# A change to a kernel

A Trainium2 kernel in raw Bass. Each change is traced through the code before it is run; then its result is given, and at the end why.

## The inputs

From the reference program:

~~~python
kernel_name = 'mk_prb_d1_jaxref_r8_3bb996'
_drawn_inputs = setup_inputs
def setup_inputs(seed: int=0):
    np.random.seed(seed)
    _w = jnp.asarray
    def _L0_attn_setup():
        import jax, jax.numpy as jnp
        import numpy as np
        H = 8
        LN_EPS = 1e-05
        key = jax.random.key(seed)
        ks = jax.random.split(key, 4)
        B, S, D = (4, 256, 128)
        x = jax.random.normal(ks[0], (B, S, D), dtype=jnp.float32)
        sc = 1.0 / np.sqrt(D)
        Wq = jax.random.normal(ks[1], (D, D), dtype=jnp.float32) * sc
        Wk = jax.random.normal(ks[2], (D, D), dtype=jnp.float32) * sc
        Wv = jax.random.normal(ks[3], (D, D * H), dtype=jnp.float32) * sc
        return {'x': x, 'Wq': Wq, 'bq': jnp.zeros((D,), jnp.float32), 'Wk': Wk, 'bk': jnp.zeros((D,), jnp.float32), 'Wv': Wv, 'bv': jnp.zeros((D * H,), jnp.float32), 'gamma': jnp.ones((D,), jnp.float32), 'beta': jnp.zeros((D,), jnp.float32)}
    _L0_attn_in = _L0_attn_setup()
    def _L0_ffn_setup():
        import jax, jax.numpy as jnp
        import numpy as np
        key = jax.random.key(seed)
        k_x, k_W, k_b, k_ids, k_w = jax.random.split(key, 5)
        N_ADAPTERS, D_OUT, D_IN = (32, 128, 128)
        B, S = (2, 256)
        K = 8
        x = jax.random.normal(k_x, (B, S, D_IN), dtype=jnp.float32)
        W = jax.random.normal(k_W, (N_ADAPTERS, D_OUT, D_IN), dtype=jnp.float32)
        b = jax.random.normal(k_b, (N_ADAPTERS, D_OUT), dtype=jnp.float32)
        ids = jax.random.randint(k_ids, (K,), 0, N_ADAPTERS, dtype=jnp.int64)
        weights = jax.random.uniform(k_w, (K,), dtype=jnp.float32)
        return {'x': x, 'W': W, 'b': b, 'ids': ids, 'weights': weights}
    _L0_ffn_in = _L0_ffn_setup()
    _d = {'L0_attn_x': _L0_attn_in['x'], 'L0_attn_Wq': _L0_attn_in['Wq'], 'L0_attn_bq': _L0_attn_in['bq'], 'L0_attn_Wk': _L0_attn_in['Wk'], 'L0_attn_bk': _L0_attn_in['bk'], 'L0_attn_Wv': _L0_attn_in['Wv'], 'L0_attn_bv': _L0_attn_in['bv'], 'L0_attn_gamma': _L0_attn_in['gamma'], 'L0_attn_beta': _L0_attn_in['beta'], 'L0_ffn_W': _L0_ffn_in['W'], 'L0_ffn_b': _L0_ffn_in['b'], 'L0_ffn_ids': _L0_ffn_in['ids'], 'L0_ffn_weights': _L0_ffn_in['weights']}
    _x0 = _d['L0_attn_x']
    _d['L0_attn_x'] = jax.random.normal(jax.random.fold_in(jax.random.key(seed), 1), (16, 256, 128), dtype=_x0.dtype)
    del _x0
    return _d
def setup_inputs(seed=0):
    import zlib
    import numpy as np
    out = dict(_drawn_inputs(seed))
    spreads = {'L0_attn_bq': (0.0, 0.8),
     'L0_attn_bk': (0.0, 0.8),
     'L0_attn_bv': (0.0, 0.493),
     'L0_attn_gamma': (1.0, 0.6),
     'L0_attn_beta': (0.0, 0.546)}
    factors = {}
    for name, (base, spread) in spreads.items():
        noise = np.random.default_rng([zlib.crc32(name.encode()), seed]).standard_normal(out[name].shape)
        drawn = base * np.exp(spread * noise) if base else spread * noise
        out[name] = jnp.asarray(drawn.astype(out[name].dtype))
    for name, factor in factors.items():
        out[name] = (out[name] * factor).astype(out[name].dtype)
    return out
~~~

## The kernel

This version passes the check below. Parts that the changes do not touch are left out, as marked.

~~~python
from contextlib import ExitStack
import concourse.bass as bass
from concourse import mybir
F32 = mybir.dt.float32
BF16 = mybir.dt.bfloat16
I32 = mybir.dt.int32
ALU = mybir.AluOpType
ACT = mybir.ActivationFunctionType
AX = mybir.AxisListType
P = 128
EPS = 1e-5
LEAD_PROJ, LEAD_VALUES = 4, 1
FIRST_SCORES, LEAD_SCORES = 10, 14
STACKS, TOKENS, VALUES, PARTS = 5, 7, 6, 4
EARLY_Z, MIDDLE_Z, EARLY_SPLIT, EARLY_QK = 2, 4, 1, 4
def build(nc, x, Wq, bq, Wk, bk, Wv, bv, gamma, beta, W, b, ids, weights, out):
    B, S, D = x.shape
    HG = Wv.shape[1]
    H = HG // D
    DK = D // H
    G = D // H
    K = ids.shape[0]
    N_AD = W.shape[0]
    TT = S // P
    NT = B * TT
    C = D // G
    A = S // C
    STACK = 6 * DK
    ROWS = STACK + 2
    HALF = H // 2
    SCALE = float(DK) ** -0.5
    assert D == P and A == 32 and G * C == D and HALF * A == P
    PAIRS = [(0, 3), (1, 4), (2, 5), (1, 3), (2, 4), (2, 3)]
    COPIES = 2 * len(PAIRS)
    x_tiles = x.rearrange("b (t p) d -> p (b t) d", p=P)
    out_tiles = out.rearrange("b (t p) d -> p (b t) d", p=P)
    with ExitStack() as ctx:
        def sb(name, shape, dt=F32):
            return ctx.enter_context(nc.sbuf_tensor(name, shape, dt))
        def ps(name, shape, dt=F32):
            return ctx.enter_context(nc.psum_tensor(name, shape, dt))
        def sem(name):
            return ctx.enter_context(nc.semaphore(name))
# ... lines 44 to 104 left out
        ROOTS = 2 * 5 * TT
# ... lines 106 to 110 left out
        def qk_bank(n):
            return vy_ps if n < EARLY_QK and n % 2 else qk_ps
        x_loaded = [sem(f"x_loaded{i}") for i in range(5)]
        ids_loaded, which_loaded, qk_loaded, wv_loaded = sem("ids_loaded"), sem("which_loaded"), sem("qk_loaded"), sem("wv_loaded")
# ... lines 115 to 123 left out
        bias_in_psum, vbias_ready = sem("bias_in_psum"), sem("vbias_ready")
        mixed_in_psum, mixed_in_sbuf = sem("mixed_in_psum"), sem("mixed_in_sbuf")
        value_weights_ready, out_bias_ready = sem("value_weights_ready"), sem("out_bias_ready")
        centered_ready = sem("centered_ready")
        z_early, z_middle, z_late = sem("z_early"), sem("z_middle"), sem("z_late")
        zt_in_psum, zt_in_sbuf = sem("zt_in_psum"), sem("zt_in_sbuf")
        qk_in_psum, qk_in_sbuf = sem("qk_in_psum"), sem("qk_in_sbuf")
        split_early, split_late = sem("split_early"), sem("split_late")
        stack_loaded = [sem(f"stack_loaded{i}") for i in range(STACKS)]
        rows_loaded = [sem(f"rows_loaded{i}") for i in range(STACKS)]
        max_scores, max_done = sem("max_scores"), sem("max_done")
        nmax_in_psum, high_ready, low_ready = sem("nmax_in_psum"), sem("high_ready"), sem("low_ready")
        exp_scores, exp_done, out_in_psum = sem("exp_scores"), sem("exp_done"), sem("out_in_psum")
        vy_in_psum, values_ready, adapters_ready = sem("vy_in_psum"), sem("values_ready"), sem("adapters_ready")
        att_ready, rden_ready, normed_ready = sem("att_ready"), sem("rden_ready"), sem("normed_ready")
        summed_ready, result_ready = sem("summed_ready"), sem("result_ready")
        stored = [sem(f"stored{i}") for i in range(2)]
        def release(engine, semaphore, value):
            if value > 0:
                engine.wait_ge(semaphore, value)
        def z_done(engine, n):
            if n < EARLY_Z:
                engine.wait_ge(z_early, TT * (n + 1))
            elif n < MIDDLE_Z:
                engine.wait_ge(z_middle, TT * (n + 1 - EARLY_Z))
            else:
                engine.wait_ge(z_late, TT * (n + 1 - MIDDLE_Z))
        def split_done(engine, n, step):
            if n < EARLY_SPLIT:
                engine.wait_ge(split_early, 4 * n + step + 1)
            else:
                engine.wait_ge(split_late, 3 * (n - EARLY_SPLIT) + step)
        def copied(engine, n):
            if n >= 0:
                engine.wait_ge(stack_loaded[n % STACKS], 16 * COPIES * (n // STACKS + 1))
        def copy_parts(engine, n, part):
            side = 0 if part < 3 else 1
            for group, pair in enumerate(PAIRS):
                if pair[side] == part:
                    engine.dma_start(stack[DK * group:DK * (group + 1), n % STACKS, side, :, :].rearrange("k h s -> k (h s)"),
                                     parts[:, n % PARTS, part, :]).then_inc(stack_loaded[n % STACKS], 16)
        def rows_done(engine, n):
            if n >= 0:
                engine.wait_ge(rows_loaded[n % STACKS], 32 * (n // STACKS + 1))
        STATS = [(0, TT), (TT, 2 * TT), (2 * TT, 5 * TT), (5 * TT, 10 * TT), (10 * TT, NT)]
        ROOT_GROUPS = 3
        def group_of(n):
            return max(g for g, (lo, hi) in enumerate(STATS) if lo <= n * TT)
        def scores_before(t):
            return min(B * H, t + 1 + LEAD_SCORES, FIRST_SCORES + 3 * (t + 1) // 2)
        def ahead(t):
            return range(scores_before(t - 1) if t else FIRST_SCORES, scores_before(t)) if t < B * H else range(0)
        def last_scored(t):
            return [n for n in range(1, B) if H * n + H - 1 in ahead(t)] if 0 <= t < B * H else []
        def load_adapters(engine, lo, hi):
            engine.wait_ge(which_loaded, 16)
            for k in range(lo, hi):
                which = engine.value_load(ids_sb[0:1, k:k + 1], min_val=0, max_val=N_AD - 1)
                engine.dma_start(wsel[:, k, :], W[bass.ds(which, 1)].rearrange("n o i -> o (n i)"))\
                      .then_inc(adapters_loaded, 16)
        block = ctx.enter_context(nc.Block())
        @block.sync
        def _(sp):
            def load_tokens(part):
                lo, hi = STATS[part]
                sp.dma_start(x_sb[:, lo:hi, :], x_tiles[:, lo:hi, :]).then_inc(x_loaded[part], 16)
            def copy(n, *which):
                if n < B:
                    release(sp, exp_scores, (n - STACKS + 1) * H)
                    for part in which:
                        if part in (2, 3):
                            sp.wait_ge(qk_in_sbuf, 2 * n + part - 1)
                        else:
                            split_done(sp, n, 2 if part in (1, 4) else 3)
                        copy_parts(sp, n, part)
            def write_rows(n):
                s = n % STACKS
                sp.wait_ge(high_ready, n + 1)
                sp.dma_start(stack[STACK:STACK + 1, s, 0, :, :].rearrange("r h s -> r (h s)"),
                             nmax_high[:, n % 2, :]).then_inc(rows_loaded[s], 16)
                sp.wait_ge(low_ready, n + 1)
                sp.dma_start(stack[STACK + 1:ROWS, s, 0, :, :].rearrange("r h s -> r (h s)"),
                             nmax_low[:, n % 2, :]).then_inc(rows_loaded[s], 16)
            def store(n):
                if 0 <= n:
                    sp.wait_ge(result_ready, n + 1)
                    sp.dma_start(out_tiles[:, n * TT:(n + 1) * TT, :], result[:, n % 2, :, :])\
                      .then_inc(stored[n % 2], 16)
            load_tokens(0)
            sp.dma_start(wq_sb[:, :], Wq).then_inc(qk_loaded, 16)
            sp.dma_start(wk_sb[:, :], Wk).then_inc(qk_loaded, 16)
            load_tokens(1)
            for side, bias in enumerate((bq, bk)):
                sp.dma_start(bqk_col[:, side:side + 1], bias.rearrange("(p a) -> p a", a=1)).then_inc(bias_loaded, 16)
            load_tokens(2)
            sp.dma_start(wv_sb[:, :], Wv).then_inc(wv_loaded, 16)
            load_adapters(sp, 0, 5)
            copy(0, 2, 1, 0)
            load_adapters(sp, 6, 7)
            load_tokens(3)
            sp.wait_ge(ones_set, 1)
            sp.dma_start(stack[STACK:ROWS, :, 1, :, :].rearrange("r s h n -> r s (h n)"), ones_bf[:, :])\
              .then_inc(ones_rows, 16)
            copy(1, 2, 3)
            copy(1, 1, 4, 0, 5)
            copy(2, 2, 3)
            load_tokens(4)
            write_rows(0)
            copy(2, 1, 4, 0, 5)
            for i in range(0, B + 1):
                copy(i + LEAD_PROJ - 1, 2, 3)
                store(i - 1)
                if i + 1 < B:
                    write_rows(i + 1)
                copy(i + LEAD_PROJ - 1, 1, 4, 0, 5)
            for q in stored:
                sp.wait_ge(q, 16 * B // 2)
        @block.gpsimd
        def _(pool):
            pool.memset(ident[:, :], 0.0).then_inc(pool_setup, 1)
            pool.memset(zeros[:, :], 0.0).then_inc(pool_setup, 1)
            pool.wait_ge(pool_setup, 2)
            pool.affine_select(out=ident[:, :], in_=ident[:, :], compare_op=ALU.not_equal, fill=1.0, base=0,
                               pattern=[[-1, P]], channel_multiplier=1).then_inc(ident_ready, 1)
            pool.wait_ge(ident_ready, 1)
            pool.tensor_copy(ident_bf[:, :], ident[:, :]).then_inc(ident_ready, 1)
            pool.tensor_copy(to_rows[:, :].rearrange("p (k h) -> p k h", k=DK),
                             ident[:, :].rearrange("p (h k) -> p k h", k=DK)).then_inc(order_ready, 1)
            pool.memset(ones_bf[:, :].bitcast(F32), 1.0 + 0.0019378662109375).then_inc(ones_set, 1)
            pool.memset(values[:, :, :, :, G:2 * G], 1.0).then_inc(pool_setup, 1)
            def diagonals():
                pool.wait_ge(mix_loaded, 32)
                pool.tensor_tensor(mix_ident[:, :, :], ident[:, :].rearrange("p (a d) -> p a d", a=1).to_broadcast([P, K, P]),
                                   mix_all[:, :].rearrange("p (k a) -> p k a", a=1).to_broadcast([P, K, P]), ALU.mult)\
                    .then_inc(diagonals_ready, 1)
            def sum_in_halves(summand, totals, semaphore):
                for done, total in enumerate(totals):
                    half = total.shape[2]
                    if done:
                        pool.wait_ge(semaphore, done)
                    pool.tensor_tensor(total, summand[:, :, 0:half], summand[:, :, half:2 * half], ALU.add)\
                        .then_inc(semaphore, 1)
                    summand = total
            def value_weights():
                pool.wait_ge(wv_loaded, 16)
                sum_in_halves(wv_sb[:, :].rearrange("p (n j) -> p n j", j=H),
                              (wv_four[:, :, :], wv_two[:, :, :], wv_sum[:, :].rearrange("p (n a) -> p n a", a=1)), wv_summed)
            def value_biases():
                pool.wait_ge(bv_loaded, 16)
                sum_in_halves(bv_sb[:, :].rearrange("p (n j) -> p n j", n=1),
                              tuple(v[:, :].rearrange("p (n j) -> p n j", n=1) for v in (bv_four, bv_two, bv_sum)), bv_summed)
                pool.wait_ge(bv_summed, 3)
                pool.tensor_scalar(bv_diag[:, :], ident[:, :], bv_sum[:, :], None, ALU.mult)
                pool.wait_ge(bias_loaded, 48)
                pool.tensor_scalar(beta_bc[:, :], ident_bf[:, :], 0.0, beta_col[:, :], ALU.mult, ALU.add)
                pool.tensor_scalar(mix_rows[:, :], ident_bf[0:K, :], 0.0, mix_col[:, :], ALU.mult, ALU.add)\
                    .then_inc(vbias_ready, 1)
            def normalize(n):
                if MIDDLE_Z <= n < B:
                    pool.wait_ge(rstd_ready, 1 + group_of(n))
                    release(pool, zt_in_psum, n - 3)
                    for t in range(TT):
                        tile = n * TT + t
                        pool.tensor_scalar(z[:, n % 4, t, :], x_sb[:, tile, :], mean_var[:, tile * 2:tile * 2 + 1],
                                           rstd[:, 1, tile:tile + 1], ALU.subtract, ALU.mult).then_inc(z_late, 1)
            def split(n):
                if EARLY_SPLIT <= n < B:
                    done = 3 * (n - EARLY_SPLIT)
                    qk_n, rest_n = qk32[:, n % PARTS, :, :], rest[:, n % 2, :, :]
                    low, middle, high = parts[:, n % PARTS, 0:6:5, :], parts[:, n % PARTS, 1:5:3, :], parts[:, n % PARTS, 2:4, :]
                    pool.wait_ge(qk_in_sbuf, 2 * n + 2)
                    pool.tensor_tensor(rest_n, qk_n, high, ALU.subtract).then_inc(split_late, 1)
                    pool.wait_ge(split_late, done + 1)
                    pool.tensor_copy(middle, rest_n).then_inc(split_late, 1)
                    pool.wait_ge(split_late, done + 2)
                    pool.tensor_tensor(low, rest_n, middle, ALU.subtract).then_inc(split_late, 1)
            def divide(n):
                if 0 <= n < B:
                    pool.wait_ge(rden_ready, n + 1)
                    pool.tensor_tensor(
                        normed[:, n % 2, :, :].rearrange("p t (c g) -> p (t c) g", g=G),
                        att[:, n % 2, :, :, 0:G].rearrange("p t c g -> p (t c) g"),
                        rden[:, n % 2, :, :].rearrange("p t (c a) -> p (t c) a", a=1).to_broadcast([P, TT * C, G]),
                        ALU.mult).then_inc(normed_ready, 1)
                    pool.wait_ge(normed_ready, n + 1)
                    pool.wait_ge(summed_ready, n + 1)
                    release(pool, stored[n % 2], 16 * (n // 2))
                    pool.tensor_tensor(result[:, n % 2, :, :].rearrange("p t d -> p (t d)"),
                                       normed[:, n % 2, :, :].rearrange("p t d -> p (t d)"),
                                       summed[:, n % 2, :, :].rearrange("p t d -> p (t d)"), ALU.add)\
                        .then_inc(result_ready, 1)
            def add_tokens(n):
                if 0 <= n < B:
                    pool.wait_ge(adapters_ready, TT * (n + 1))
                    release(pool, result_ready, n - 1)
                    pool.tensor_tensor(summed[:, n % 2, :, :].rearrange("p t d -> p (t d)"),
                                       adapters[:, n % VALUES, :, :].rearrange("p t d -> p (t d)"),
                                       x_flat[:, n * TT * D:(n + 1) * TT * D], ALU.add).then_inc(summed_ready, 1)
            def output_bias():
                pool.wait_ge(mixed_in_sbuf, 3)
                for t in range(TT):
                    last = pool.tensor_tensor(
                        out_bias[:, t, :].rearrange("p (c g) -> p c g", g=G),
                        adapter_bias[:, :].rearrange("p (c g) -> p c g", g=G),
                        value_bias[:, t:t + 1, :].to_broadcast([P, C, G]), ALU.add)
                last.then_inc(out_bias_ready, 1)
            steps = [0]
            def reciprocal_roots(group):
                lo, hi = STATS[group]
                v, y, h, t = var_in[:, :, lo:hi], rstd[:, :, lo:hi], minus_half[:, :, lo:hi], step[:, :, lo:hi]
                def link(ins):
                    steps[0] += 1
                    ins.then_inc(newton_done, 1)
                    pool.wait_ge(newton_done, steps[0])
                pool.wait_ge(seed_ready, group - ROOT_GROUPS + 1)
                pool.tensor_scalar(h, v, -0.5, None, ALU.mult)
                for last in (False, False, True):
                    link(pool.tensor_tensor(t, y, y, ALU.mult))
                    link(pool.tensor_tensor(t, t, h, ALU.mult))
                    link(pool.tensor_scalar(t, t, 1.5, None, ALU.add))
                    if last:
                        pool.tensor_tensor(y, y, t, ALU.mult).then_inc(rstd_ready, 1)
                        pool.wait_ge(rstd_ready, group + 1)
                    else:
                        link(pool.tensor_tensor(y, y, t, ALU.mult))
                link(pool.tensor_tensor(t[:, 1, :], v[:, 1, :], y[:, 1, :], ALU.mult))
                pool.tensor_tensor(ratio[:, lo:hi], t[:, 1, :], y[:, 0, :], ALU.mult).then_inc(ratio_ready, 1)
            pool.wait_ge(z_early, TT)
            diagonals()
            pool.wait_ge(ids_loaded, 16)
            pool.indirect_dma_start(bsel[:, :], None, b, bass.IndirectOffsetOnAxis(ap=ids_col[:, 0:1], axis=0))\
                .then_inc(abias_loaded, 16)
            pool.wait_ge(z_early, TT * EARLY_Z)
            value_weights()
            value_biases()
            split(1)
            normalize(4)
            split(2)
            output_bias()
            reciprocal_roots(ROOT_GROUPS)
            for i in range(0, B + 1):
                divide(i - 1)
                split(i + LEAD_PROJ - 1)
                add_tokens(i)
                if i == 4:
                    reciprocal_roots(ROOT_GROUPS + 1)
                normalize(i + LEAD_PROJ + 1)
        @block.scalar
        def _(act):
            act.dma_start(beta_col[:, :], beta.rearrange("(p a) -> p a", a=1)).then_inc(bias_loaded, 16)
            act.dma_start(gamma_col[:, :], gamma.rearrange("(p a) -> p a", a=1)).then_inc(qk_loaded, 16)
            act.dma_start(ids_sb[:, :], ids.rearrange("(a k) -> a k", a=1)).then_inc(which_loaded, 16)
            act.wait_ge(ones_ready, 1)
            nc.scalar.activation(warm[:, 0:1], ones[:, 0:1], ACT.Sqrt)
            act.dma_start(mix_all[:, :], weights.rearrange("(a k) -> a k", a=1).to_broadcast([P, K]))\
               .then_inc(mix_loaded, 16)
            act.dma_start(ids_col[:, :], ids.rearrange("(k a) -> k a", a=1)).then_inc(ids_loaded, 16)
            def roots(group):
                lo, hi = STATS[group]
                act.wait_ge(var_ready, 2 * group + 2)
                nc.scalar.activation(std0_ps[:, :, lo:hi], var_ps[:, :, lo:hi], ACT.Sqrt).then_inc(std_ready, 1)
            def weights_in_order():
                act.wait_ge(qk_loaded, 48)
                for w, scaled in ((wq_sb, wqg), (wk_sb, wkg)):
                    nc.scalar.activation(scaled[:, :].rearrange("p (k h) -> p k h", k=DK),
                                         w[:, :].rearrange("p (h k) -> p k h", k=DK), ACT.Copy, scale=gamma_col[:, :])\
                        .then_inc(weights_ready, 1)
            def negated_means(group):
                lo, hi = STATS[group]
                nc.scalar.activation(neg_mean[:, lo:hi], mean_var[:, :].rearrange("p (n a) -> p n a", a=2)[:, lo:hi, 0],
                                     ACT.Copy, scale=-1.0).then_inc(centered_ready, 1)
            def normalize(n):
                m = n - EARLY_Z
                act.wait_ge(rstd_ready, 1 + group_of(n))
                act.wait_ge(centered_ready, 1 + m)
                for t in range(TT):
                    tile = n * TT + t
                    last = nc.scalar.activation(centered[:, m % 2, t, :], x_sb[:, tile, :], ACT.Identity,
                                                bias=neg_mean[:, tile:tile + 1])
                last.then_inc(centered_ready, 1)
                act.wait_ge(centered_ready, 2 + m)
                for t in range(TT):
                    tile = n * TT + t
                    nc.scalar.activation(z[:, n % 4, t, :], centered[:, m % 2, t, :], ACT.Copy,
                                         scale=rstd[:, 1, tile:tile + 1]).then_inc(z_middle, 1)
            def mixed():
                act.wait_ge(mixed_in_psum, 2)
                nc.scalar.activation(w_vy[:, D:2 * D], adapt_ps, ACT.Copy).then_inc(mixed_in_sbuf, 1)
            def mixed_biases():
                nc.scalar.activation(adapter_bias[:, :], abias_ps, ACT.Copy).then_inc(mixed_in_sbuf, 1)
                for t in range(TT):
                    for j in range(HALF):
                        q, head = slice(A * j, A * j + A), (t * HALF + j) * G
                        last = nc.scalar.activation(value_bias[q, t, :], vbias_ps[q, head:head + G], ACT.Copy)
                last.then_inc(mixed_in_sbuf, 1)
            def exponential(n, u):
                if 0 <= n < B:
                    act.wait_ge(exp_scores, n * H + u + 1)
                    if u % HALF == 0:
                        release(act, out_in_psum, 2 * n + u // HALF - 1)
                    nc.scalar.activation(probs[:, u, :, :], exp_ps[u % 2][:, :, :], ACT.Exp, scale=SCALE)\
                        .then_inc(exp_done, 1)
            def tokens(n):
                if n < B:
                    act.wait_ge(zt_in_psum, n + 1)
                    release(act, vy_in_psum, n - TOKENS + 1)
                    nc.scalar.activation(zt_sb[:, n % TOKENS, :], zt_ps[:, 0:S], ACT.Copy).then_inc(zt_in_sbuf, 1)
            def queries_keys(n, side):
                if n < B:
                    if side == 0:
                        act.wait_ge(qk_in_psum, n + 1)
                        copied(act, n - PARTS)
                        if n == 0:
                            act.wait_ge(bias_ready, 1)
                    bias = bias_qk[:, side:side + 1]
                    made = qk_bank(n)[:, side, :]
                    if n >= EARLY_SPLIT:
                        nc.scalar.activation(qk32[:, n % PARTS, side, :], made, ACT.Identity, bias=bias)
                    nc.scalar.activation(parts[:, n % PARTS, 2 + side, :], made, ACT.Identity, bias=bias)\
                        .then_inc(qk_in_sbuf, 1)
            def maxima(n):
                if 0 <= n < B:
                    act.wait_ge(nmax_in_psum, n + 1)
                    rows_done(act, n - 2)
                    nc.scalar.activation(nmax_high[:, n % 2, :], nmax_ps, ACT.Copy).then_inc(high_ready, 1)
            def value_columns(n):
                if 0 <= n < B:
                    act.wait_ge(vy_in_psum, n + 1)
                    release(act, out_in_psum, 2 * (n - VALUES) + 2)
                    if n == 0:
                        act.wait_ge(pool_setup, 3)
                    for t in range(TT):
                        last = nc.scalar.activation(values[:, n % VALUES, t, :, 0:G],
                                                    vy_ps[:, t, 0:D].rearrange("p (h g) -> p h g", g=G), ACT.Copy)
                    last.then_inc(values_ready, 1)
            roots(0)
            weights_in_order()
            act.dma_start(mix_col[:, :], weights.rearrange("(k a) -> k a", a=1)).then_inc(mix_loaded, 16)
            load_adapters(act, 5, 6)
            tokens(0)
            act.dma_start(bv_sb[:, :], bv.rearrange("(n j) -> n j", j=H)).then_inc(bv_loaded, 16)
            roots(1)
            queries_keys(0, 0)
            queries_keys(0, 1)
            act.wait_ge(qk_in_sbuf, 2)
            copy_parts(act, 0, 3)
            tokens(1)
            split_done(act, 0, 2)
            copy_parts(act, 0, 4)
            split_done(act, 0, 3)
            copy_parts(act, 0, 5)
            queries_keys(1, 0)
            queries_keys(1, 1)
            load_adapters(act, 7, K)
            roots(2)
            negated_means(2)
            normalize(2)
            normalize(3)
            nc.scalar.activation(warm[:, 1:2], ones[:, 0:1], ACT.Exp)
            tokens(2)
            tokens(3)
            queries_keys(2, 0)
            queries_keys(2, 1)
            maxima(0)
            mixed()
            queries_keys(3, 0)
            queries_keys(3, 1)
            mixed_biases()
            for i in range(0, B + 1):
                for u in range(H):
                    exponential(i, u)
                    if u == 2:
                        tokens(i + LEAD_PROJ)
                    for n in last_scored(i * H + u - 1):
                        maxima(n)
                    if (i, u) == (0, 1):
                        value_columns(0)
                    if u == 3:
                        value_columns(i + LEAD_VALUES)
                    if u >= 6:
                        queries_keys(i + LEAD_PROJ, u - 6)
        @block.vector
        def _(dve):
            done = [0]
            def link(ins):
                done[0] += 1
                ins.then_inc(dve_setup, 1)
                dve.wait_ge(dve_setup, done[0])
            mv = mean_var[:, :].rearrange("p (n a) -> p n a", a=2)
            def tile_statistics(lo, hi):
                for n in range(lo, hi):
                    last = nc.vector.bn_stats(bn[:, n, :], x_sb[:, n, :])
                link(last)
                for n in range(lo, hi):
                    last = nc.vector.bn_aggr(mv[:, n, :], bn[:, n, :])
                link(last)
            def variances(group):
                lo, hi = STATS[group]
                made = var_ps if group < ROOT_GROUPS else var_in
                nc.vector.tensor_scalar(made[:, 0, lo:hi], mv[:, lo:hi, 1], EPS, None, ALU.add).then_inc(var_ready, 1)
                nc.vector.tensor_scalar(made[:, 1, lo:hi], mv[:, lo:hi, 1], 1.0 + EPS, EPS * EPS,
                                        ALU.mult, ALU.add).then_inc(var_ready, 1)
            def deviations(group):
                lo, hi = STATS[group]
                v, s0, s1 = (a[:, :, lo:hi] for a in (var_ps, std0_ps, std_ps))
                r0, h1 = rstd0[:, :, lo:hi], half_std[:, :, lo:hi]
                dve.wait_ge(std_ready, group + 1)
                link(nc.vector.reciprocal(r0, s0))
                link(nc.vector.scalar_tensor_tensor(h1, v, 0.5, r0, ALU.mult, ALU.mult))
                link(nc.vector.scalar_tensor_tensor(s1, s0, 0.5, h1, ALU.mult, ALU.add))
                nc.vector.reciprocal(rstd[:, :, lo:hi], s1).then_inc(rstd_ready, 1)
                dve.wait_ge(rstd_ready, group + 1)
            def seeds(group):
                lo, hi = STATS[group]
                dve.wait_ge(var_ready, 2 * group + 2)
                link(nc.vector.tensor_scalar(rstd[:, :, lo:hi].bitcast(I32), var_in[:, :, lo:hi].bitcast(I32), 1, None,
                                             ALU.logical_shift_right))
                nc.vector.tensor_scalar(rstd[:, :, lo:hi].bitcast(I32), rstd[:, :, lo:hi].bitcast(I32), -1, 0x5f3759df,
                                        ALU.mult, ALU.add).then_inc(seed_ready, 1)
            def ratios():
                hi = STATS[ROOT_GROUPS][0]
                link(nc.vector.tensor_tensor(ratio[:, 0:hi], std_ps[:, 1, 0:hi], rstd[:, 0, 0:hi], ALU.mult))
            def normalize(n):
                for t in range(TT):
                    tile = n * TT + t
                    nc.vector.tensor_scalar(z[:, n % 4, t, :], x_sb[:, tile, :], mean_var[:, tile * 2:tile * 2 + 1],
                                            rstd[:, 1, tile:tile + 1], ALU.subtract, ALU.mult).then_inc(z_early, 1)
            def split(n):
                low, middle, high = parts[:, n, 0:6:5, :], parts[:, n, 1:5:3, :], parts[:, n, 2:4, :]
                dve.wait_ge(qk_in_sbuf, 2 * n + 2)
                for side in range(2):
                    nc.vector.scalar_tensor_tensor(rest_ps[:, side, :], qk_bank(n)[:, side, :], bias_qk[:, side:side + 1],
                                                   parts[:, n, 2 + side, :], ALU.add, ALU.subtract).then_inc(split_early, 1)
                dve.wait_ge(split_early, 4 * n + 2)
                nc.vector.tensor_copy(middle, rest_ps[:, :, :]).then_inc(split_early, 1)
                dve.wait_ge(split_early, 4 * n + 3)
                nc.vector.tensor_tensor(low, rest_ps[:, :, :], middle, ALU.subtract).then_inc(split_early, 1)
            def bias_in_order_of_heads():
                dve.wait_ge(bias_heads_in_psum, 1)
                nc.vector.tensor_tensor(bias_heads[:, :], bias_heads_ps, bqk_col[:, :], ALU.add)\
                    .then_inc(bias_heads_ready, 1)
            def biases():
                dve.wait_ge(bias_in_psum, 1)
                nc.vector.tensor_copy(bias_qk[:, :], bias_ps).then_inc(bias_ready, 1)
            def value_weights():
                dve.wait_ge(wv_summed, 3)
                nc.vector.tensor_scalar(w_vy[:, 0:D], wv_sum[:, :], gamma_col[:, :], None, ALU.mult)\
                    .then_inc(value_weights_ready, 1)
            def maximum(m):
                n, u = m // H, m % H
                if u == 0:
                    release(dve, nmax_in_psum, n - 1)
                dve.wait_ge(max_scores, m + 1)
                nc.vector.tensor_reduce(nmax[:, n % 2, u * TT:(u + 1) * TT], max_ps[u % 2][:, :, :], AX.X,
                                        ALU.max, negate=True).then_inc(max_done, 1)
            def maxima_low(n):
                dve.wait_ge(high_ready, n + 1)
                rows_done(dve, n - 2)
                nc.vector.tensor_tensor(nmax_low[:, n % 2, :], nmax_ps, nmax_high[:, n % 2, :], ALU.subtract)\
                    .then_inc(low_ready, 1)
            def mixture(n):
                if 0 <= n < B:
                    if n == 0:
                        dve.wait_ge(out_bias_ready, 1)
                    group = group_of(n)
                    if group >= ROOT_GROUPS and STATS[group][0] == n * TT:
                        dve.wait_ge(ratio_ready, group - ROOT_GROUPS + 1)
                    dve.wait_ge(values_ready, n + 1)
                    release(dve, summed_ready, n - VALUES + 1)
                    for t in range(TT):
                        tile = n * TT + t
                        nc.vector.scalar_tensor_tensor(adapters[:, n % VALUES, t, :], vy_ps[:, t, D:2 * D],
                                                       ratio[:, tile:tile + 1], out_bias[:, t, :],
                                                       ALU.mult, ALU.add).then_inc(adapters_ready, 1)
            def attended(n):
                if 0 <= n < B:
                    dve.wait_ge(out_in_psum, 2 * n + 2)
                    release(dve, normed_ready, n - 1)
                    nc.vector.transpose(att[:, n % 2, :, :, :].rearrange("p t c g -> p (t c) g"),
                                        out_ps[:, :].rearrange("p (t a c) -> p t c a", t=TT, c=C))\
                        .then_inc(att_ready, 1)
            def denominators(n):
                if 0 <= n < B:
                    dve.wait_ge(att_ready, n + 1)
                    nc.vector.reciprocal(rden[:, n % 2, :, :], att[:, n % 2, :, :, G]).then_inc(rden_ready, 1)
            nc.vector.memset(ones[:, :], 1.0).then_inc(ones_ready, 1)
            dve.wait_ge(x_loaded[0], 16)
            tile_statistics(*STATS[0])
            variances(0)
            deviations(0)
            normalize(0)
            dve.wait_ge(bias_loaded, 48)
            bias_in_order_of_heads()
            dve.wait_ge(x_loaded[1], 16)
            tile_statistics(*STATS[1])
            variances(1)
            biases()
            deviations(1)
            normalize(1)
            split(0)
            dve.wait_ge(x_loaded[2], 16)
            tile_statistics(*STATS[2])
            variances(2)
            deviations(2)
            ratios()
            for m in range(H):
                maximum(m)
            value_weights()
            dve.wait_ge(x_loaded[3], 16)
            tile_statistics(STATS[3][0], STATS[3][0] + 4)
            maxima_low(0)
            tile_statistics(STATS[3][0] + 4, STATS[3][1])
            variances(3)
            seeds(3)
            for m in range(H, FIRST_SCORES):
                maximum(m)
            for i in range(0, B + 1):
                for u in range(H):
                    for m in ahead(i * H + u):
                        maximum(m)
                    for n in last_scored(i * H + u - 2):
                        maxima_low(n)
                    if u == 1:
                        attended(i - 1)
                        denominators(i - 1)
                    if (i, u) == (0, 2):
                        mixture(0)
                    if u == 5:
                        mixture(i + LEAD_VALUES)
                    if i in (1, 2, 3) and u == 6:
                        lo = STATS[4][0] + 4 * (i - 1)
                        if i == 1:
                            dve.wait_ge(x_loaded[4], 16)
                        tile_statistics(lo, lo + 4)
                        if i == 3:
                            variances(4)
                            seeds(4)
        @block.tensor
        def _(pe):
            issued = {"zt": 0, "nmax": 0}
            pe.wait_ge(ident_ready, 2)
            def keep_warm(count):
                for _ in range(count):
                    nc.tensor.matmul(max_ps[1][:, :, :].rearrange("p t s -> p (t s)"), ident_bf[:, :], zeros[:, :].bitcast(BF16), start=True, stop=True,
                                     skip_group_check=True)
            def bias_in_order_of_heads():
                pe.wait_ge(qk_loaded, 48)
                pe.wait_ge(bias_loaded, 48)
                nc.tensor.matmul(bias_heads_ps[:, 0:1], wq_sb[:, :], beta_col[:, :], start=True, stop=True)
                nc.tensor.matmul(bias_heads_ps[:, 1:2], wk_sb[:, :], beta_col[:, :], start=True, stop=True)\
                    .then_inc(bias_heads_in_psum, 1)
            def biases():
                pe.wait_ge(order_ready, 1)
                pe.wait_ge(bias_heads_ready, 1)
                nc.tensor.matmul(bias_ps, to_rows[:, :], bias_heads[:, :], start=True, stop=True).then_inc(bias_in_psum, 1)
            def mixed_biases():
                pe.wait_ge(abias_loaded, 16)
                pe.wait_ge(vbias_ready, 1)
                nc.tensor.matmul(abias_ps, mix_rows[:, :], bsel[:, :], start=True, stop=True)
                pe.wait_ge(wv_summed, 3)
                nc.tensor.matmul(vbias_ps, beta_bc[:, :], wv_sum[:, :], start=True, stop=False)
                nc.tensor.matmul(vbias_ps, ones[:, :], bv_diag[:, :], start=False, stop=True).then_inc(mixed_in_psum, 1)
            def mixing(lo, hi):
                if lo == 0:
                    pe.wait_ge(diagonals_ready, 1)
                    pe.wait_ge(adapters_loaded, 16 * K)
                for k in range(lo, hi):
                    last = nc.tensor.matmul(adapt_ps, wsel[:, k, :], mix_ident[:, k, :],
                                            start=(k == 0), stop=(k == K - 1))
                if hi == K:
                    last.then_inc(mixed_in_psum, 1)
            def score(m):
                n, u = m // H, m % H
                s = n % STACKS
                if u == 0:
                    copied(pe, n)
                release(pe, max_done, m - 1)
                for t in range(TT):
                    last = nc.tensor.matmul(max_ps[u % 2][:, t, :], stack[0:STACK, s, 0, u, t * P:(t + 1) * P],
                                            stack[0:STACK, s, 1, u, :], start=True, stop=True)
                last.then_inc(max_scores, 1)
            def shifted(n, u):
                if 0 <= n < B:
                    s = n % STACKS
                    if u == 0:
                        rows_done(pe, n)
                        if n == 0:
                            pe.wait_ge(ones_rows, 16)
                    release(pe, exp_done, n * H + u - 1)
                    for t in range(TT):
                        last = nc.tensor.matmul(exp_ps[u % 2][:, t, :], stack[:, s, 1, u, t * P:(t + 1) * P],
                                                stack[:, s, 0, u, :], start=True, stop=True)
                    last.then_inc(exp_scores, 1)
            def product(n, group):
                if 0 <= n < B:
                    pe.wait_ge(exp_done, n * H + (group + 1) * HALF)
                    if group == 0:
                        if n == 0:
                            pe.wait_ge(mixed_in_sbuf, 3)
                        pe.wait_ge(values_ready, n + 1)
                        release(pe, att_ready, n)
                    for t in range(TT):
                        for j in range(HALF):
                            u = group * HALF + j
                            last = nc.tensor.matmul(out_ps[j * A:(j + 1) * A, group * S:(group + 1) * S],
                                                    values[:, n % VALUES, t, u, :], probs[:, u, t, :],
                                                    start=(t == 0), stop=(t == TT - 1), skip_group_check=True)
                    last.then_inc(out_in_psum, 1)
            def transposes(n):
                if n < B:
                    z_done(pe, n)
                    release(pe, zt_in_sbuf, issued["zt"])
                    release(pe, low_ready, issued["nmax"])
                    for t in range(TT):
                        last = nc.tensor.transpose(zt_ps[:, t * P:(t + 1) * P], z[:, n % 4, t, :], ident[:, :])
                    last.then_inc(zt_in_psum, 1)
                    issued["zt"] += 1
            def maxima(n):
                pe.wait_ge(max_done, n * H + H)
                release(pe, zt_in_sbuf, issued["zt"])
                release(pe, low_ready, issued["nmax"])
                nc.tensor.transpose(nmax_ps, nmax[:, n % 2, :], ident[:, :]).then_inc(nmax_in_psum, 1)
                issued["nmax"] += 1
            def queries_keys(n):
                if n < B:
                    pe.wait_ge(zt_in_sbuf, n + 1)
                    if n == 0:
                        pe.wait_ge(weights_ready, 2)
                    if n == 2:
                        split_done(pe, 0, 1)
                    release(pe, qk_in_sbuf, 2 * (n - 1) if n <= EARLY_QK else 2 * n)
                    for side, w in enumerate((wqg, wkg)):
                        last = nc.tensor.matmul(qk_bank(n)[:, side, :], w[:, :], zt_sb[:, n % TOKENS, :],
                                                start=True, stop=True)
                    last.then_inc(qk_in_psum, 1)
            def values_adapters(n):
                if 0 <= n < B:
                    if n == 0:
                        pe.wait_ge(value_weights_ready, 1)
                        pe.wait_ge(mixed_in_sbuf, 1)
                        pe.wait_ge(qk_in_sbuf, 2 * EARLY_QK)
                    pe.wait_ge(zt_in_sbuf, n + 1)
                    release(pe, adapters_ready, n * TT)
                    for t in range(TT):
                        last = nc.tensor.matmul(vy_ps[:, t, :], zt_sb[:, n % TOKENS, t * P:(t + 1) * P], w_vy[:, :],
                                                start=True, stop=True)
                    last.then_inc(vy_in_psum, 1)
            keep_warm(8)
            bias_in_order_of_heads()
            keep_warm(2)
            transposes(0)
            biases()
            queries_keys(0)
            keep_warm(2)
            transposes(1)
            keep_warm(2)
            queries_keys(1)
            keep_warm(4)
            for m in range(3):
                score(m)
            mixed_biases()
            score(3)
            mixing(0, 2)
            score(4)
            transposes(2)
            score(5)
            mixing(2, 4)
            transposes(3)
            score(6)
            queries_keys(2)
            score(7)
            mixing(4, K)
            maxima(0)
            queries_keys(3)
            for m in range(H, FIRST_SCORES):
                score(m)
            for i in range(0, B + 1):
                for u in range(H):
                    for m in ahead(i * H + u):
                        score(m)
                    for n in last_scored(i * H + u - 2):
                        maxima(n)
                    shifted(i, u)
                    if (i, u) == (0, 0):
                        values_adapters(0)
                    if u == 1:
                        product(i - 1, 1)
                    if u == 2:
                        transposes(i + LEAD_PROJ)
                    if u == 3:
                        values_adapters(i + LEAD_VALUES)
                    if u == 5:
                        queries_keys(i + LEAD_PROJ)
                    if u == 6:
                        product(i, 0)
    return nc
_INS = ['L0_attn_x', 'L0_attn_Wq', 'L0_attn_bq', 'L0_attn_Wk', 'L0_attn_bk', 'L0_attn_Wv', 'L0_attn_bv',
        'L0_attn_gamma', 'L0_attn_beta', 'L0_ffn_W', 'L0_ffn_b', 'L0_ffn_ids', 'L0_ffn_weights']
_OUTS = [((16, 256, 128), 'float32')]
def kernel(**inputs):
    import numpy as _np
    import concourse.bacc as _bacc
    from concourse import mybir as _mybir
    from concourse.bass_utils import run_bass_kernel_spmd as _run
    nc = _bacc.Bacc("TRN2", target_bir_lowering=False, num_devices=1)
    arrays, args = {}, []
    for name in _INS:
        a = _np.ascontiguousarray(inputs[name])
        arrays[f"in_{name}_dram"] = a
        args.append(nc.dram_tensor(f"in_{name}_dram", a.shape, _mybir.dt.from_np(a.dtype), kind="ExternalInput").ap())
    for i, (shape, dtype) in enumerate(_OUTS):
        dt = _mybir.dt.from_np(_np.dtype(dtype))
        args.append(nc.dram_tensor(f"out_{i}_dram", shape, dt, kind="ExternalOutput").ap())
    build(nc, *args)
    r = _run(nc, [arrays], core_ids=[0])
    return r.results[0]["out_0_dram"]
~~~

## The check

Each version is built for the chip and then run in the instruction-level simulator with its race detector on. The run must end, and the outputs must be finite and agree with the reference within bounds. A version can fail by a data race, a semaphore race, a deadlock, NaN or inf, wrong values, a read of memory that it has not written, or a refusal by the build. The simulator fills memory that was never written with NaN and refuses most reads of bytes that still belong to an earlier tile. The race detector takes semaphore waits and drains, with what follows from them, as order. Queue order serves between TensorE's matmuls and transposes, except in the row-tile case below; on another engine it does not order a compute instruction's write after an earlier compute instruction's read, whatever the distance. It also counts as data races, when nothing orders them, two engines on one PSUM bank and 32-partition quadrant, reads included; two matmuls from different row tiles of one tiling mode into one bank and quadrant; and two Pool instructions in which different Q7 cores both read or both write the same 16 partitions, the cores being counted from each operand's start partition. A wait on an engine's compute instruction covers its earlier compute instructions. Most reads of SBUF or PSUM bytes last written under another tensor's name are refused, padding included.

## Change 1, to the kernel above

~~~diff
--- before.py
+++ after.py
@@ -170,7 +170,7 @@
         def group_of(n):
             return max(g for g, (lo, hi) in enumerate(STATS) if lo <= n * TT)
         def scores_before(t):
-            return min(B * H, t + 1 + LEAD_SCORES, FIRST_SCORES + 3 * (t + 1) // 2)
+            return min(B * H, t + 1 + LEAD_SCORES, FIRST_SCORES + 5 * (t + 1) // 4)
         def ahead(t):
             return range(scores_before(t - 1) if t else FIRST_SCORES, scores_before(t)) if t < B * H else range(0)
         def last_scored(t):
@@ -220,11 +220,11 @@
             load_adapters(sp, 0, 5)
             copy(0, 2, 1, 0)
             load_adapters(sp, 6, 7)
-            load_tokens(3)
             sp.wait_ge(ones_set, 1)
             sp.dma_start(stack[STACK:ROWS, :, 1, :, :].rearrange("r s h n -> r s (h n)"), ones_bf[:, :])\
               .then_inc(ones_rows, 16)
             copy(1, 2, 3)
+            load_tokens(3)
             copy(1, 1, 4, 0, 5)
             copy(2, 2, 3)
             load_tokens(4)
@@ -360,13 +360,12 @@
             normalize(4)
             split(2)
             output_bias()
-            reciprocal_roots(ROOT_GROUPS)
             for i in range(0, B + 1):
                 divide(i - 1)
                 split(i + LEAD_PROJ - 1)
                 add_tokens(i)
-                if i == 4:
-                    reciprocal_roots(ROOT_GROUPS + 1)
+                if i in (0, 4):
+                    reciprocal_roots(ROOT_GROUPS + i // 4)
                 normalize(i + LEAD_PROJ + 1)
         @block.scalar
         def _(act):
@@ -486,22 +485,20 @@
             queries_keys(2, 1)
             maxima(0)
             mixed()
-            queries_keys(3, 0)
-            queries_keys(3, 1)
             mixed_biases()
             for i in range(0, B + 1):
                 for u in range(H):
                     exponential(i, u)
-                    if u == 2:
-                        tokens(i + LEAD_PROJ)
                     for n in last_scored(i * H + u - 1):
                         maxima(n)
-                    if (i, u) == (0, 1):
+                    if (i, u) == (0, 2):
                         value_columns(0)
                     if u == 3:
                         value_columns(i + LEAD_VALUES)
-                    if u >= 6:
-                        queries_keys(i + LEAD_PROJ, u - 6)
+                    if u == 4:
+                        tokens(i + LEAD_PROJ)
+                    if u < 2:
+                        queries_keys(i + LEAD_PROJ - 1, u)
         @block.vector
         def _(dve):
             done = [0]
@@ -632,9 +629,6 @@
             dve.wait_ge(x_loaded[3], 16)
             tile_statistics(STATS[3][0], STATS[3][0] + 4)
             maxima_low(0)
-            tile_statistics(STATS[3][0] + 4, STATS[3][1])
-            variances(3)
-            seeds(3)
             for m in range(H, FIRST_SCORES):
                 maximum(m)
             for i in range(0, B + 1):
@@ -643,13 +637,19 @@
                         maximum(m)
                     for n in last_scored(i * H + u - 2):
                         maxima_low(n)
-                    if u == 1:
+                    if u == 2:
                         attended(i - 1)
                         denominators(i - 1)
                     if (i, u) == (0, 2):
                         mixture(0)
-                    if u == 5:
+                    if u == 4:
                         mixture(i + LEAD_VALUES)
+                    if (i, u) == (0, 3):
+                        tile_statistics(STATS[3][0] + 4, STATS[3][0] + 7)
+                    if (i, u) == (0, 5):
+                        tile_statistics(STATS[3][0] + 7, STATS[3][1])
+                        variances(3)
+                        seeds(3)
                     if i in (1, 2, 3) and u == 6:
                         lo = STATS[4][0] + 4 * (i - 1)
                         if i == 1:
@@ -794,7 +794,6 @@
             score(7)
             mixing(4, K)
             maxima(0)
-            queries_keys(3)
             for m in range(H, FIRST_SCORES):
                 score(m)
             for i in range(0, B + 1):
@@ -805,17 +804,19 @@
                         maxima(n)
                     shifted(i, u)
                     if (i, u) == (0, 0):
+                        queries_keys(3)
+                    if (i, u) == (0, 1):
                         values_adapters(0)
                     if u == 1:
                         product(i - 1, 1)
                     if u == 2:
+                        values_adapters(i + LEAD_VALUES)
+                    if u == 4:
                         transposes(i + LEAD_PROJ)
-                    if u == 3:
-                        values_adapters(i + LEAD_VALUES)
-                    if u == 5:
-                        queries_keys(i + LEAD_PROJ)
                     if u == 6:
                         product(i, 0)
+                    if u == 7:
+                        queries_keys(i + LEAD_PROJ)
     return nc
 _INS = ['L0_attn_x', 'L0_attn_Wq', 'L0_attn_bq', 'L0_attn_Wk', 'L0_attn_bk', 'L0_attn_Wv', 'L0_attn_bv',
         'L0_attn_gamma', 'L0_attn_beta', 'L0_ffn_W', 'L0_ffn_b', 'L0_ffn_ids', 'L0_ffn_weights']
~~~

### Trace

**Step 1. Hunks in order.**
- `scores_before`: the slope drops from 3/2 to 5/4. This touches `ahead`, `last_scored` and their users on PE, ACT and DVE.
- Sync: `load_tokens(3)` (`x_sb`, `x_loaded[3]`) moves behind `copy(1, 2, 3)`.
- Pool: `reciprocal_roots(3)` moves from before the loop to i = 0, after `add_tokens(0)`.
- ACT: `queries_keys(3, ·)` leaves the prologue, and `queries_keys(i+3, u)` now runs at u = 0, 1. `tokens(i+4)` moves from u = 2, ahead of the `maxima` loop, to u = 4, behind it. `value_columns(0)` moves to (0,2).
- DVE: group 3's remaining statistics move to (0,3) and (0,5). `attended` and `denominators` move to u = 2, `mixture(i+1)` to u = 4.
- PE: `queries_keys(3)` goes to (0,0), `values_adapters(0)` to (0,1), `values_adapters(i+1)` to u = 2, `transposes(i+4)` to u = 4, `queries_keys(i+4)` to u = 7.

**Step 2. The score schedule.** B = 16, H = 8, TT = 2. `scores_before(t)` = min(128, t+15, 10 + 5(t+1)//4). Values: t=0: 11, t=1: 12, t=2: 13, t=3: 15, t=4: 16, t=5: 17, t=7: 20, t=10: min(25, 10+13) = 23, t=11: min(26, 10+15) = 25, t=16: 31, t=17: 32. The sequence never falls, so each score is issued once. The last scores of the batches are:
- n=1, m=15: `ahead(4)` = {15}.
- n=2, m=23: `ahead(11)` = {23, 24}.
- n=3, m=31: `ahead(17)` = {31}.
- Later, `ahead(t)` = {t+14}, so m = 8n+7 falls at t = 8n-7, u = 1.

ACT handles batch n one t later, PE and DVE two t later.

**Step 3. Does late `load_tokens(3)` starve DVE?** `copy(1, 2, 3)` waits for `qk_in_sbuf` 3 and 4, from ACT's prologue `queries_keys(1, ·)`. Those need PE `queries_keys(1)` and z from `normalize(1)` on DVE, which precedes `dve.wait_ge(x_loaded[3], 16)`. No cycle forms. The statistics pieces are tiles 10–13, 14–16 and 17–19, which cover (10, 20), each closed by `link`. `variances(3)` follows them.

**Step 4. Entry to the loop around `vy_ps`.** Can `queries_keys(3)` overwrite a live bank? It waits for `qk_in_sbuf >= 4`, the end of ACT's reads of batch 1 there. ACT then reads batch 3 at (0,0) and (0,1). `values_adapters(0)` on PE at (0,1) waits for `qk_in_sbuf >= 8`. ACT gets there through `exponential(0,1)`, whose `shifted(0,1)` is issued earlier in the same PE trip. No cycle, and the reads are over before the overwrite.

`values_adapters(1)` at (0,2) waits for `adapters_ready >= 2`. This needs DVE `mixture(0)` at (0,2), then `values_ready` 1 from ACT `value_columns(0)` at (0,2), then `exponential(0,2)`. `shifted(0,2)` precedes `values_adapters(1)` on PE. `out_bias_ready` comes from Pool before its loop, after `mixed_in_sbuf` 3 from ACT's prologue. The chain completes.

**Step 5. Pool at i = 0.** `split(3)` needs `qk_in_sbuf` 8, met at ACT (0,1). `add_tokens(0)` needs `adapters_ready` 2. `reciprocal_roots(3)` needs `seed_ready` 1 from DVE (0,5). `normalize(5)` then needs `rstd_ready` 4, which that call gives. DVE waits on none of it before (0,5). `transposes(4)` at t = 4 needs `z_late` 2, from `normalize(4)` before Pool's loop.

**Step 6. The query banks.** `queries_keys(4)` on PE at t = 7 writes `qk_ps` after `qk_in_sbuf >= 6`, so batch 2 has been read; ACT drains it at t = 8, 9. `queries_keys(5)` would wait for 10, which batch 4 supplies. The order across engines holds.

**Step 7. `zt` and `nmax` at n = 1.** Both PE functions carry `release(pe, zt_in_sbuf, issued["zt"])` and `release(pe, low_ready, issued["nmax"])`. Do ACT's `tokens` and `maxima` appear in the same order as PE's `transposes` and `maxima`? On PE, `transposes(4)` at t = 4 makes `issued["zt"]` = 5; `maxima(1)` at t = 6 waits for `zt_in_sbuf >= 5` and `low_ready >= 1`. On ACT, `tokens(4)` is at t = 4 and `maxima(1)` at t = 5. The orders agree, so batch 1 passes.

**Step 8. The same at n = 2.** PE:
- t = 12 (i=1, u=4): `last_scored(10)` is empty. `shifted(1,4)`, then `transposes(5)`, after which `issued["zt"]` = 6.
- t = 13: `last_scored(11)` = [2], so `maxima(2)` waits for `max_done >= 24`, then `zt_in_sbuf >= 6`, and only then increments `nmax_in_psum` to 3.

ACT at t = 12:
- `exponential(1,4)`.
- `for n in last_scored(i * H + u - 1)`, which is `last_scored(11)` = [2]: `maxima(2)` executes `act.wait_ge(nmax_in_psum, n + 1)`, that is 3.
- Only afterwards `if u == 4: tokens(i + LEAD_PROJ)`, that is `tokens(5)`.

The increments of `zt_in_sbuf` come only from `tokens`: `tokens(0)` to `tokens(4)` give 5. The sixth is `tokens(5)`, queued behind ACT's wait for `nmax_in_psum` 3. PE's third increment of `nmax_in_psum` is queued behind the wait for `zt_in_sbuf` 6. Each engine waits for the other's later instruction.

**Step 9. Can anything else break the cycle?** No other instruction increments either semaphore. The count of 5 before `tokens(5)` was checked from four prologue calls plus the one at i = 0. The `//` applies to `5 * (t + 1)`, giving 60//4 = 15 at t = 11 and 55//4 = 13 at t = 10, so m = 23 really lands in `ahead(11)`. The cycle does not depend on timing.

**Step 10. Other batches.** For n >= 3, ACT's `maxima` falls at u = 2 and PE's at u = 3, both before the u = 4 `tokens` and `transposes`. Only batch 2 crosses.

**Step 11. Remaining hazards before t = 12.** `attended(0)` at (1,2) waits for `out_in_psum` 2, and PE issues `product(0, 1)` at (1,1). ACT `queries_keys(4, 0)` waits through `copied(act, 0)` for part slot 0. `score(24)` at t = 11 needs batch 3's copies, of which those of parts 1, 4, 0 and 5 follow `write_rows(1)` on sync; its `high_ready` 2 and `low_ready` 2 come at t = 5 and 6. All these complete. The PSUM declarations are in the lines left out, so aliasing of small tiles is not judged.

**Step 12. Weighing.** No race was found among the trips before the stall. The crossing at t = 12 and 13 is certain on every schedule: the forecast is that PE, ACT, then every engine stops, a deadlock.

Verdict before the run: it deadlocks (chance of passing: 2 in 100).

### Result

The version deadlocked.

~~~text
DeadlockException: Deadlock detected!
simulate(): machine quiescent with 6 timeline(s) still parked — deadlock:
  Core 0: ACT waits for PE, PE waits for ACT.
  Core 0: ACT is stuck at I-1090 (EventSemaphore, just before kernel.py:447): nmax_in_psum (Sem162) is 2 and must be >= 3. PE I-2401 (Matmult, kernel.py:745) would add 1, but comes 1 instruction after I-2400, where PE is stuck; 13 more instructions would add to it.
  Core 0: PE is stuck at I-2400 (EventSemaphore, just before kernel.py:745): zt_in_sbuf (Sem145) is 5 and must be >= 6. ACT I-1093 (Activation, kernel.py:429) would add 1, but comes 2 instructions after I-1090, where ACT is stuck; 10 more instructions would add to it.
  Core 0: DVE is stuck at I-1728 (EventSemaphore, just before kernel.py:579): high_ready (Sem163) is 2 and must be >= 3. ACT I-1091 (Activation, kernel.py:447) would add 1, but comes 1 instruction after I-1090, where ACT is stuck; 13 more instructions would add to it.
  Core 0: PL is stuck at I-665 (TensorTensor, kernel.py:303): rden_ready (Sem172) is 1 and must be >= 2. DVE I-1757 (Reciprocal, kernel.py:605) would add 1, but comes 19 instructions after I-1728, where DVE is stuck; 14 more instructions would add to it.
  Core 0: SP is stuck at I-232 (DMACopy, kernel.py:202): high_ready (Sem163) is 2 and must be >= 3. ACT I-1091 (Activation, kernel.py:447) would add 1, but comes 1 instruction after I-1090, where ACT is stuck; 13 more instructions would add to it.
~~~

## Trying a fix

Step 8 found this fault: ACT's stop at `nmax_in_psum` 2 of 3 is `maxima(2)`, and PE's at `zt_in_sbuf` 5 of 6 is its own `maxima(2)`. ACT must run `tokens(5)` first, as PE issues `transposes(5)` first; only the order inside ACT's trip needs mending.

~~~diff
--- before.py
+++ after.py
@@ -490,4 +490,6 @@
                 for u in range(H):
                     exponential(i, u)
+                    if u == 4:
+                        tokens(i + LEAD_PROJ)
                     for n in last_scored(i * H + u - 1):
                         maxima(n)
@@ -496,6 +498,4 @@
                     if u == 3:
                         value_columns(i + LEAD_VALUES)
-                    if u == 4:
-                        tokens(i + LEAD_PROJ)
                     if u < 2:
                         queries_keys(i + LEAD_PROJ - 1, u)
~~~

At t = 12 `tokens(5)` needs only `transposes(5)`, whose waits for `zt_in_sbuf` 5 and `low_ready` 2 are already met; it supplies the sixth count before ACT asks for `nmax_in_psum` 3. Batch 1 keeps its order, and from batch 3 on both `maxima` calls stay ahead of u = 4. The remaining risk is a fault after the old stall, or aliasing in the left-out PSUM declarations; the recounted waits make a pass likely. Chance of passing: 90 in 100.

The patched version passed the check.

The run confirms the cycle and its cure in the simulator; the patched version was not run on a chip. The patch cures the fault with no added wait and keeps every placement of the change by `u`. In ACT's trip for batch 2, `maxima(2)` now comes behind `tokens(5)`. Instead of the patch, placing PE's `transposes` at `u == 5`, behind its `maxima(2)`, would also align the two engines, but was not run.

## Why change 1 failed

The rule that decides the case is in the code: an engine passes its waits in program order, so two engines stop for good when each waits for a count that only instructions queued behind the other's wait can add.

In the first kernel, ACT's `tokens` stood before the `last_scored` loop. There `ahead(9)` ended batch 2, so ACT's calls met in one trip, `tokens` first, as on PE.

A chip would hang too: the waits cannot be met on any timing, and the Trainium skill's page "Debugging Trainium Hangs" names unsatisfiable semaphore waits as a cause of hangs.

The trace in hindsight. The trace's forecast of a deadlock was right. Step 8 decided it, by walking ACT and PE through t = 12 and 13. Step 9 closed the escape with the `//` arithmetic and the count of `tokens` calls. Step 10 rightly confines the crossing to batch 2.

The patched version's pass settles, for the simulator, the doubts that steps 3 to 6 closed by reading, since those placements remain in it. It also covers the unseen PSUM declarations that step 11 left unjudged.

To carry over. When a change shifts a computed schedule or moves calls within a trip, list for each engine the order of the calls that wait on each other, for every batch. Look first at the trip where the computed call and the fixed call fall in the same trip on one engine.
